# A change to a kernel

A Trainium2 kernel in Tile for eight cores. Each change is traced through the code before it is run; then its result is given, and at the end why.

## The inputs

From the reference program:

~~~python
kernel_name = 'mk_xattn_ffn_d1_seqx_r8_694b48'
~~~

The reference program's inputs, by name, type and shape, before any split over the cores:

~~~text
x: bfloat16 [8, 256, 128]
ctx_2048: bfloat16 [8, 512, 256]
L0_xattn_w_qkv: bfloat16 [384, 128]
L0_xattn_w_proj: bfloat16 [128, 128]
L0_xattn_b_proj: bfloat16 [128]
L0_ffn_conf_w: bfloat16 [8, 128]
L0_ffn_conf_b: bfloat16 [8]
L0_ffn_gate_w: bfloat16 [8, 512, 128]
L0_ffn_up_w: bfloat16 [8, 512, 128]
L0_ffn_down_w: bfloat16 [8, 128, 512]
L0_ffn_wealth: bfloat16 [8]
~~~

## The kernel

This version passes the check below.

~~~python
from concourse import bass, mybir
from concourse.masks import make_identity
F32 = mybir.dt.float32
BF = mybir.dt.bfloat16
ACT = mybir.ActivationFunctionType
ALU = mybir.AluOpType
AX = mybir.AxisListType
ENG = mybir.EngineType
SAFE = 60.0
GROUPS = [list(range(8))]
def input_shard_spec():
    d = ("core_a", "core_b", "hbm")
    return {
        "x": (d, None, None),
        "ctx_2048": (d, None, None),
        "L0_ffn_gate_w": (d, None, None),
        "L0_ffn_up_w": (d, None, None),
        "L0_ffn_down_w": (d, None, None),
    }
def kernel(tc, ins, outs):
    nc = tc.nc
    out = outs[0]
    x, ctx = ins["x"], ins["ctx_2048"]
    NI = 2
    with (
        tc.sbuf_pool(name="const", bufs=1) as cp,
        tc.sbuf_pool(name="work", bufs=3) as wp,
        tc.sbuf_pool(name="pexp", bufs=9) as pp,
        tc.psum_pool(name="psS", bufs=3) as psS,
        tc.psum_pool(name="psA", bufs=2) as psA,
    ):
        x_sb = cp.tile([128, 2, 128], BF, name="x_sb")
        wq_sb = cp.tile([128, 3, 128], BF, name="wq_sb")
        ctx_sb = cp.tile([128, 4, 256], BF, name="ctx_sb")
        nc.sync.dma_start(out=x_sb[:, 0, :], in_=x[0, 0:128, :])
        nc.sync.dma_start(out=wq_sb[:], in_=ins["L0_xattn_w_qkv"][:, :].rearrange("(t p) c -> p t c", p=128))
        nc.sync.dma_start(out=ctx_sb[:], in_=ctx[0].rearrange("(t p) c -> p t c", p=128))
        nc.sync.dma_start(out=x_sb[:, 1, :], in_=x[0, 128:256, :])
        gw_sb = cp.tile([128, 4, 128], BF, name="gw_sb")
        uw_sb = cp.tile([128, 4, 128], BF, name="uw_sb")
        dw_sb = cp.tile([128, 512], BF, name="dw_sb")
        nc.sync.dma_start(out=gw_sb[:], in_=ins["L0_ffn_gate_w"][0].rearrange("(t p) c -> p t c", p=128))
        nc.sync.dma_start(out=uw_sb[:], in_=ins["L0_ffn_up_w"][0].rearrange("(t p) c -> p t c", p=128))
        nc.sync.dma_start(out=dw_sb[:], in_=ins["L0_ffn_down_w"][0])
        wp_sb = cp.tile([128, 128], BF, name="wp_sb")
        nc.sync.dma_start(out=wp_sb[:], in_=ins["L0_xattn_w_proj"][:, :])
        cw_sb = cp.tile([8, 128], BF, name="cw_sb")
        nc.sync.dma_start(out=cw_sb[:], in_=ins["L0_ffn_conf_w"][:, :])
        bp_sb = cp.tile([128, 128], BF, name="bp_sb")
        nc.sync.dma_start(out=bp_sb[:], in_=ins["L0_xattn_b_proj"][:].partition_broadcast(128))
        cb_sb = cp.tile([1, 8], BF, name="cb_sb")
        nc.sync.dma_start(out=cb_sb[:], in_=ins["L0_ffn_conf_b"][:].unsqueeze(0))
        we_sb = cp.tile([128, 8], BF, name="we_sb")
        nc.sync.dma_start(out=we_sb[:], in_=ins["L0_ffn_wealth"][:].partition_broadcast(128))
        with tc.manual_schedule(engines={ENG.PE, ENG.Activation, ENG.DVE, ENG.Pool}):
            ident = cp.tile([128, 128], BF, name="ident")
            maskf = cp.tile([128, 16, 128], BF, name="maskf")
            msk = cp.tile([128, 16], BF, name="msk")
            warm = cp.tile([128, 512], BF, name="warm")
            epst = cp.tile([128, 1], F32, name="epst")
            ones1 = cp.tile([1, 128], BF, name="ones1")
            hwe = cp.tile([128, 8], F32, name="hwe")
            neghalf = cp.tile([128, 1], F32, name="neghalf")
            vx = cp.tile([128, 6, 16, 9], BF, name="vx")
            iota8 = cp.tile([128, 8], F32, name="iota8")
            nc.vector.memset(warm[:], 0.0)
            nc.vector.memset(epst[:], 1e-5)
            nc.gpsimd.memset(msk[:], 1.0)
            nc.gpsimd.affine_select(out=msk[:], in_=msk[:], pattern=[[-8, 16]], base=0, channel_multiplier=1, compare_op=ALU.is_ge, fill=0.0)
            nc.gpsimd.affine_select(out=msk[:], in_=msk[:], pattern=[[8, 16]], base=7, channel_multiplier=-1, compare_op=ALU.is_ge, fill=0.0)
            def mask_piece(i):
                nc.vector.tensor_copy(out=maskf[:, i * 4:i * 4 + 4, :], in_=msk[:, i * 4:i * 4 + 4].unsqueeze(2).to_broadcast([128, 4, 128]))
            make_identity(nc, ident[:])
            nc.gpsimd.memset(neghalf[:], -0.5)
            nc.gpsimd.memset(ones1[:], 1.0)
            nc.gpsimd.memset(vx[:, :, :, 8:9], 1.0)
            nc.gpsimd.iota(iota8[:], pattern=[[1, 8]], base=0, channel_multiplier=0, allow_small_or_imprecise_dtypes=True)
            def ln_stats(src, tag, act=False, mid=()):
                mid = list(mid)
                st = wp.tile([128, 6], F32, name="st", tag="st" + tag)
                mv = wp.tile([128, 2], F32, name="mv", tag="mv" + tag)
                rs = wp.tile([128, 1], F32, name="rs", tag="rs" + tag)
                nc.vector.bn_stats(out=st[:], in_=src)
                if mid:
                    mid.pop(0)()
                nc.vector.bn_aggr(out=mv[:], in_=st[:])
                if act:
                    nc.scalar.activation(out=rs[:], in_=mv[:, 1:2], func=ACT.Sqrt, bias=epst[:])
                    if mid:
                        mid.pop(0)()
                    nc.vector.reciprocal(out=rs[:], in_=rs[:])
                else:
                    nc.vector.tensor_scalar(out=mv[:, 1:2], in0=mv[:, 1:2], scalar1=1e-5, scalar2=None, op0=ALU.add)
                    nc.gpsimd.tensor_tensor(out=rs[:], in0=mv[:, 1:2], in1=neghalf[:], op=ALU.pow)
                    if mid:
                        mid.pop(0)()
                return mv, rs
            def ln_apply(src, dst, mv, rs):
                nc.vector.tensor_scalar(out=dst, in0=src, scalar1=mv[:, 0:1], scalar2=rs[:], op0=ALU.subtract, op1=ALU.mult)
            xn = cp.tile([128, 2, 128], BF, name="xn")
            wqT = cp.tile([128, 3, 128], BF, name="wqT")
            kT = cp.tile([128, 768], BF, name="kT")
            xnT = cp.tile([128, 256], BF, name="xnT")
            qT = cp.tile([128, 256], BF, name="qT")
            qblk = cp.tile([128, 2, 16, 128], BF, name="qblk")
            def warm_up(n):
                ps = psS.tile([128, 2, 512], F32, name="wps", tag="s")
                for i in range(n):
                    nc.tensor.matmul(ps[:, 0, :], warm[:, 0:128], warm[:], start=True, stop=True)
            def xn_transpose(t):
                ps = psA.tile([128, 128], BF, name="pst", tag="a")
                nc.tensor.transpose(ps[:], xn[:, t, :], ident[:])
                nc.vector.tensor_copy(out=xnT[:, t * 128:(t + 1) * 128], in_=ps[:])
            def q_proj(t):
                qk = psA.tile([128, 128], F32, name="qk", tag="a")
                nc.tensor.matmul(qk[:], wqT[:, 0, :], xnT[:, t * 128:(t + 1) * 128], start=True, stop=True)
                nc.vector.tensor_copy(out=qT[:, t * 128:(t + 1) * 128], in_=qk[:])
            def q_block(t, hq, eng):
                eng.tensor_tensor(
                    out=qblk[:, t, hq * 4:hq * 4 + 4, :],
                    in0=qT[:, t * 128:(t + 1) * 128].unsqueeze(1).to_broadcast([128, 4, 128]),
                    in1=maskf[:, hq * 4:hq * 4 + 4, :], op=ALU.mult)
            NOP = lambda: None
            warm_up(6)
            mask_piece(0)
            mask_piece(1)
            mv0, rs0 = ln_stats(x_sb[:, 0, :], "a", True, mid=[NOP, lambda: mask_piece(2)])
            nc.scalar.preload_act_table_set("exp_and_others")
            ln_apply(x_sb[:, 0, :], xn[:, 0, :], mv0, rs0)
            ps = psS.tile([128, 3, 128], BF, name="pst", tag="s")
            for t in range(3):
                nc.tensor.transpose(ps[:, t, :], wq_sb[:, t, :], ident[:])
            nc.vector.tensor_copy(out=wqT[:, 0, :], in_=ps[:, 0, :])
            mask_piece(3)
            xn_transpose(0)
            mv1, rs1 = ln_stats(x_sb[:, 1, :], "a", False)
            psk = psS.tile([128, 4, 128], BF, name="pst", tag="s")
            for t in range(4):
                nc.tensor.transpose(psk[:, t, :], ctx_sb[:, t, 0:128], ident[:])
            nc.scalar.copy(out=kT[:, 0:512], in_=psk[:].rearrange("p a b -> p (a b)"))
            nc.scalar.copy(out=wqT[:, 1:3, :], in_=ps[:, 1:3, :])
            q_proj(0)
            nc.gpsimd.tensor_copy(out=vx[:, 0:4, :, 0:8], in_=ctx_sb[:, :, 128:256].rearrange("p t (h d) -> p t h d", d=8))
            SC = 8 ** -0.5
            x1 = cp.tile([128, 2, 128], F32, name="x1")
            x2 = cp.tile([128, 2, 128], BF, name="x2")
            x2T = cp.tile([128, 256], BF, name="x2T")
            comb = cp.tile([128, 2, 8], F32, name="comb")
            xb = cp.tile([128, 2, 128], F32, name="xb")
            ob = cp.tile([128, 2, 128], BF, name="ob")
            wT = [cp.tile([128, 4, 128], BF, name=f"wT{j}") for j in range(3)]
            wall = [cp.tile([128, 8, 4, 128], BF, name=f"wall{j}") for j in range(3)]
            wpT = cp.tile([128, 128], BF, name="wpT")
            cwT = cp.tile([128, 8], BF, name="cwT")
            sps, pes = {}, {}
            def s_mm(g, mid=None, split=False):
                t, j = divmod(g, 12)
                if split:
                    sp = [psA.tile([128, 512], F32, name="sp1", tag="a") for _ in range(2)]
                    pes[g] = pp.tile([128, 2, 4, 128], BF, name="pe", tag="pe")
                else:
                    sps[g] = sp3 = psS.tile([128, 2, 512], F32, name="sp", tag="s")
                    sp = [sp3[:, b, :] for b in range(2)]
                for b in range(2):
                    kt, hq = divmod(2 * j + b, 4)
                    if mid:
                        mid(hq)
                    r = slice(hq * 32, hq * 32 + 32)
                    nc.tensor.matmul(sp[b][:], kT[r, kt * 128:(kt + 1) * 128],
                                     qblk[r, t, hq * 4:hq * 4 + 4, :].rearrange("p a b -> p (a b)"), start=True, stop=True)
                    if split:
                        nc.scalar.activation(out=pes[g][:, b].rearrange("p b c -> p (b c)"), in_=sp[b][:], func=ACT.Exp, scale=SC)
            def s_exp(g):
                sp = sps.pop(g)
                pes[g] = pe = pp.tile([128, 2, 4, 128], BF, name="pe", tag="pe")
                nc.scalar.activation(out=pe[:].rearrange("p a b c -> p a (b c)"), in_=sp[:], func=ACT.Exp, scale=SC)
            def pv_unit(o, pe, j):
                for b in range(2):
                    u = 2 * j + b
                    kt, hq = u // 4, u % 4
                    for hh in range(4):
                        h = hq * 4 + hh
                        nc.tensor.matmul(o[:, h, :], pe[:, b, hh, :], vx[:, kt, h, :],
                                         start=(u == 0 and hh == 0), stop=(kt == 5), skip_group_check=True)
            def self_x():
                xn_transpose(1)
            def self_kq():
                qk = psA.tile([128, 2, 256], F32, name="qk", tag="a")
                nc.tensor.matmul(qk[:, 0, :], wqT[:, 1, :], xnT[:], start=True, stop=True)
                nc.tensor.matmul(qk[:, 1, 0:128], wqT[:, 0, :], xnT[:, 128:256], start=True, stop=True)
                nc.vector.tensor_copy(out=kT[:, 512:768], in_=qk[:, 0, :])
                nc.vector.tensor_copy(out=qT[:, 128:256], in_=qk[:, 1, 0:128])
            def self_v():
                vs = psA.tile([128, 2, 128], F32, name="vs", tag="a")
                for t in range(2):
                    nc.tensor.matmul(vs[:, t, :], xnT[:, t * 128:(t + 1) * 128], wqT[:, 2, :], start=True, stop=True)
                nc.vector.tensor_copy(out=vx[:, 4:6, :, 0:8], in_=vs[:].rearrange("p t (h d) -> p t h d", d=8))
            def wtrans(j):
                srcw = (gw_sb, uw_sb, dw_sb)[j]
                ps = psA.tile([128, 4, 128], BF, name="pst", tag="a")
                for t in range(4):
                    s = srcw[:, t, :] if j < 2 else srcw[:, t * 128:(t + 1) * 128]
                    nc.tensor.transpose(ps[:, t, :], s, ident[:])
                nc.vector.tensor_copy(out=wT[j][:], in_=ps[:])
            def wgather(j):
                with tc.collective(replica_groups=GROUPS, shared_outs=[wall[j][:]], sems=1) as cc:
                    cc.remote_dma_broadcast_einops(
                        wall[j][:].rearrange("p r a b -> p r (a b)"), wT[j][:].rearrange("p a b -> p (a b)"), remote_sem=cc.sems[0], repeat="R p f -> S p R f")
                    cc.wait_inc(cc.sems[0], 16, acquire=[wall[j][:]])
            def small_trans():
                ps = psA.tile([128, 2, 128], BF, name="pst", tag="a")
                nc.tensor.transpose(ps[:, 0, :], wp_sb[:], ident[:])
                nc.tensor.transpose(ps[:, 1, 0:8], cw_sb[:], ident[0:8, 0:8])
                nc.vector.tensor_copy(out=wpT[:], in_=ps[:, 0, :])
                nc.vector.tensor_copy(out=cwT[:], in_=ps[:, 1, 0:8])
                nc.gpsimd.tensor_scalar(out=hwe[:], in0=we_sb[:], scalar1=0.5, scalar2=None, op0=ALU.mult)
                for t in range(2):
                    nc.gpsimd.tensor_tensor(out=xb[:, t, :], in0=x_sb[:, t, :], in1=bp_sb[:], op=ALU.add)
            def chain(t, o):
                S = {}
                def d0():
                    rd = wp.tile([128, 16], F32, name="rd")
                    nc.vector.reciprocal(out=rd[:], in_=o[:, :, 8])
                    S["a"] = a = wp.tile([128, 16, 8], BF, name="a")
                    nc.vector.tensor_tensor(out=a[:], in0=o[:, :, 0:8], in1=rd[:].unsqueeze(2).to_broadcast([128, 16, 8]), op=ALU.mult)
                def p1():
                    ps = psA.tile([128, 128], BF, name="pst", tag="a")
                    nc.tensor.transpose(ps[:], S["a"][:].rearrange("p h d -> p (h d)"), ident[:])
                    S["aT"] = aT = wp.tile([128, 128], BF, name="aT")
                    nc.vector.tensor_copy(out=aT[:], in_=ps[:])
                def p2a():
                    pj = psA.tile([128, 128], F32, name="pj", tag="a")
                    nc.tensor.matmul(pj[:], aT_fb[:, t * 128:(t + 1) * 128], wpT[:], start=True, stop=False)
                    nc.tensor.matmul(pj[:], S["aT"][:], wpT[:], start=False, stop=True)
                    nc.vector.tensor_tensor(out=x1[:, t, :], in0=pj[:], in1=xb[:, t, :], op=ALU.add)
                    S["st"] = st = wp.tile([128, 6], F32, name="st", tag="stb")
                    nc.vector.bn_stats(out=st[:], in_=x1[:, t, :])
                def p2b():
                    S["mv"] = mv = wp.tile([128, 2], F32, name="mv", tag="mvb")
                    S["rs"] = rs = wp.tile([128, 1], F32, name="rs", tag="rsb")
                    nc.vector.bn_aggr(out=mv[:], in_=S["st"][:])
                    nc.vector.tensor_scalar(out=mv[:, 1:2], in0=mv[:, 1:2], scalar1=1e-5, scalar2=None, op0=ALU.add)
                    nc.gpsimd.tensor_tensor(out=rs[:], in0=mv[:, 1:2], in1=neghalf[:], op=ALU.pow)
                def p2c():
                    ln_apply(x1[:, t, :], x2[:, t, :], S["mv"], S["rs"])
                def p3():
                    ps = psA.tile([128, 128], BF, name="pst", tag="a")
                    nc.tensor.transpose(ps[:], x2[:, t, :], ident[:])
                    nc.vector.tensor_copy(out=x2T[:, t * 128:(t + 1) * 128], in_=ps[:])
                def p4():
                    S["lg"] = lg = psA.tile([128, 8], F32, name="lg", tag="a")
                    nc.tensor.matmul(lg[:], ones1[:], cb_sb[:], start=True, stop=False)
                    nc.tensor.matmul(lg[:], x2T[:, t * 128:(t + 1) * 128], cwT[:], start=False, stop=True)
                def p5():
                    S["z"] = z = wp.tile([128, 8], F32, name="z")
                    nc.scalar.activation(out=z[:], in_=S["lg"][:], func=ACT.Tanh, scale=0.5)
                def p6a():
                    z = S["z"]
                    nc.vector.scalar_tensor_tensor(out=z[:], in0=z[:], scalar=1.0, in1=hwe[:], op0=ALU.add, op1=ALU.mult)
                    S["m8"] = m8 = wp.tile([128, 8], F32, name="m8")
                    nc.vector.max(out=m8[:], in_=z[:])
                def p6b():
                    z, m8 = S["z"], S["m8"]
                    S["dl"] = dl = wp.tile([128, 1], F32, name="dl")
                    nc.vector.tensor_tensor(out=dl[:], in0=m8[:, 0:1], in1=m8[:, 1:2], op=ALU.subtract)
                    i8 = wp.tile([128, 8], mybir.dt.uint32, name="i8")
                    nc.vector.max_index(i8[:], m8[:], z[:])
                    idf = wp.tile([128, 2], F32, name="idf")
                    nc.gpsimd.tensor_copy(out=idf[:], in_=i8[:, 0:2])
                    hot = [wp.tile([128, 8], F32, name=f"hot{i}") for i in range(2)]
                    for i in range(2):
                        nc.gpsimd.tensor_scalar(out=hot[i][:], in0=iota8[:], scalar1=idf[:, i:i + 1], scalar2=0.5, op0=ALU.is_equal, op1=ALU.mult)
                    S["sum"] = sm = wp.tile([128, 8], F32, name="sm")
                    S["dif"] = df = wp.tile([128, 8], F32, name="df")
                    nc.gpsimd.tensor_tensor(out=df[:], in0=hot[0][:], in1=hot[1][:], op=ALU.subtract)
                    nc.gpsimd.tensor_tensor(out=sm[:], in0=hot[0][:], in1=hot[1][:], op=ALU.add)
                def p7a():
                    nc.scalar.activation(out=S["dl"][:], in_=S["dl"][:], func=ACT.Tanh, scale=0.5)
                def p7b():
                    nc.vector.scalar_tensor_tensor(out=comb[:, t, :], in0=S["dif"][:], scalar=S["dl"][:], in1=S["sum"][:], op0=ALU.mult, op1=ALU.add)
                return dict(d0=d0, p1=p1, p2a=p2a, p2b=p2b, p2c=p2c, p3=p3, p4=p4, p5=p5, p6a=p6a, p6b=p6b, p7a=p7a, p7b=p7b)
            def f_gu(t, e):
                gu = psS.tile([128, 2, 4, 128], F32, name="gu", tag="s")
                for half in range(2):
                    for c in range(4):
                        nc.tensor.matmul(gu[:, half, c, :], wall[half][:, e, c, :], x2T[:, t * 128:(t + 1) * 128], start=True, stop=True)
                return gu
            F = {}
            def f_gu_(u):
                F[u] = {"gu": f_gu(*u)}
            def f_silu(u, tanh=False):
                F[u]["sil"] = sil = wp.tile([128, 4, 128], BF, name="sil")
                if tanh:
                    nc.scalar.activation(out=sil[:], in_=F[u]["gu"][:, 0], func=ACT.Tanh, scale=0.5)
                else:
                    nc.scalar.activation(out=sil[:], in_=F[u]["gu"][:, 0], func=ACT.Silu)
            def f_mul(u, tanh=False):
                gu, sil = F[u]["gu"], F[u]["sil"]
                F[u]["hh"] = hh = wp.tile([128, 4, 128], BF, name="hh")
                if tanh:
                    th = wp.tile([128, 4, 128], BF, name="th")
                    nc.vector.scalar_tensor_tensor(out=th[:], in0=sil[:], scalar=1.0, in1=gu[:, 0], op0=ALU.add, op1=ALU.mult)
                    nc.vector.scalar_tensor_tensor(out=hh[:], in0=gu[:, 1], scalar=0.5, in1=th[:], op0=ALU.mult, op1=ALU.mult)
                else:
                    nc.vector.tensor_tensor(out=hh[:], in0=gu[:, 1], in1=sil[:], op=ALU.mult)
            def f_down(u):
                t, e = u
                F[u]["dn"] = dn = psA.tile([128, 128], F32, name="dn", tag="a")
                for c in range(4):
                    nc.tensor.matmul(dn[:], F[u]["hh"][:, c, :], wall[2][:, e, c, :], start=(c == 0), stop=(c == 3))
            def f_acc(u):
                t, e = u
                dn = F.pop(u)["dn"]
                if e < 6:
                    sc = wp.tile([128, 128], F32, name="sc")
                    if t == 1 or e >= NI:
                        nc.scalar.activation(out=sc[:], in_=dn[:], func=ACT.Copy, scale=comb[:, t, e:e + 1])
                    else:
                        nc.vector.tensor_scalar(out=sc[:], in0=dn[:], scalar1=comb[:, t, e:e + 1], scalar2=None, op0=ALU.mult)
                    nc.gpsimd.tensor_tensor(out=x1[:, t, :], in0=sc[:], in1=x1[:, t, :], op=ALU.add)
                else:
                    nc.vector.scalar_tensor_tensor(
                        out=(x1 if e < 7 else ob)[:, t, :], in0=dn[:], scalar=comb[:, t, e:e + 1], in1=x1[:, t, :], op0=ALU.mult, op1=ALU.add)
            every = cp.tile([128, 2, 8, 128], BF, name="every")
            def send(t):
                with tc.collective(replica_groups=GROUPS, shared_outs=[every[:, t]], sems=1) as cc:
                    cc.remote_dma_broadcast_einops(every[:, t], ob[:, t, :], remote_sem=cc.sems[0], repeat="R p f -> S p R f")
                    cc.wait_inc(cc.sems[0], 16, acquire=[every[:, t]])
                nc.sync.dma_start(out=out[:, t * 128:(t + 1) * 128, :].rearrange("b p c -> p b c"), in_=every[:, t])
            sq = cp.tile([128, 1024], BF, name="sq")
            nmax = cp.tile([16, 4], F32, name="nmax")
            okt = cp.tile([16, 2], BF, name="okt")
            flag = cp.tile([1, 1], mybir.dt.int32, name="flag")
            af = cp.tile([128, 2, 16, 8], BF, name="af")
            aT_fb = cp.tile([128, 256], BF, name="aT_fb")
            def sq_ctx():
                nc.vector.tensor_tensor(out=sq[:, 0:512], in0=kT[:, 0:512], in1=kT[:, 0:512], op=ALU.mult)
            def sq_self():
                nc.gpsimd.memset(okt[:, 1:2], 1.0)
                nc.gpsimd.memset(aT_fb[:], 0.0)
                nc.vector.tensor_tensor(out=sq[:, 512:768], in0=kT[:, 512:768], in1=kT[:, 512:768], op=ALU.mult)
                nc.vector.tensor_tensor(out=sq[:, 768:1024], in0=qT[:], in1=qT[:], op=ALU.mult)
            def norm_ctx():
                pn = psA.tile([16, 512], F32, name="pn", tag="a")
                nc.tensor.matmul(pn[:], msk[:], sq[:, 0:512], start=True, stop=True)
                nc.vector.tensor_reduce(out=nmax[:, 0:1], in_=pn[:], axis=AX.X, op=ALU.max)
            def norm_self():
                pn = psA.tile([16, 2, 256], F32, name="pn", tag="a")
                nc.tensor.matmul(pn[:].rearrange("p a b -> p (a b)"), msk[:], sq[:, 512:1024], start=True, stop=True)
                nc.vector.tensor_reduce(out=nmax[:, 1:3], in_=pn[:], axis=AX.X, op=ALU.max)
                nc.vector.tensor_tensor(out=nmax[:, 3:4], in0=nmax[:, 0:1], in1=nmax[:, 1:2], op=ALU.max)
                nc.vector.tensor_tensor(out=nmax[:, 3:4], in0=nmax[:, 3:4], in1=nmax[:, 2:3], op=ALU.mult)
                nc.vector.tensor_scalar(out=okt[:, 0:1], in0=nmax[:, 3:4], scalar1=8.0 * SAFE * SAFE, scalar2=None, op0=ALU.is_le)
            pfs = {}
            def norm_count():
                pfs[0] = pf = psA.tile([1, 1], F32, name="pf", tag="a")
                nc.tensor.matmul(pf[:], okt[:, 0:1], okt[:, 1:2], start=True, stop=True)
            def norm_flag():
                nc.vector.tensor_scalar(out=flag[:], in0=pfs[0][:], scalar1=15.5, scalar2=None, op0=ALU.is_lt)
            def true_max_attention():
                for hq in range(4):
                    q_block(1, hq, nc.vector)
                for t in range(2):
                    with tc.For_i(0, 16) as h:
                        ql = qblk[:, t, bass.ds(h, 1), :].rearrange("p a b -> p (a b)")
                        sp = psS.tile([128, 2, 512], F32, name="sp", tag="s")
                        sf = sp[:].rearrange("p a b -> p (a b)")
                        nc.tensor.matmul(sf[:, 0:512], ql, kT[:, 0:512], start=True, stop=True)
                        nc.tensor.matmul(sf[:, 512:768], ql, kT[:, 512:768], start=True, stop=True)
                        nm = wp.tile([128, 1], F32, name="nm")
                        nc.vector.tensor_reduce(out=nm[:], in_=sf[:, 0:768], axis=AX.X, op=ALU.max)
                        nc.vector.tensor_scalar(out=nm[:], in0=nm[:], scalar1=-SC, scalar2=None, op0=ALU.mult)
                        pq = wp.tile([128, 768], BF, name="pq")
                        nc.scalar.activation(out=pq[:], in_=sf[:, 0:768], func=ACT.Exp, scale=SC, bias=nm[:])
                        pt = psA.tile([128, 6, 128], BF, name="pt", tag="a")
                        for kt in range(6):
                            nc.tensor.transpose(pt[:, kt, :], pq[:, kt * 128:(kt + 1) * 128], ident[:])
                        pT = wp.tile([128, 6, 128], BF, name="pT")
                        nc.vector.tensor_copy(out=pT[:], in_=pt[:])
                        of = sf[:, 768:777]
                        for kt in range(6):
                            nc.tensor.matmul(of, pT[:, kt, :], vx[:, kt, bass.ds(h, 1), :].rearrange("p a b -> p (a b)"), start=(kt == 0), stop=(kt == 5))
                        rf = wp.tile([128, 1], F32, name="rf")
                        nc.vector.reciprocal(out=rf[:], in_=of[:, 8:9])
                        nc.vector.tensor_scalar(out=af[:, t, bass.ds(h, 1), :].rearrange("p a b -> p (a b)"), in0=of[:, 0:8], scalar1=rf[:], scalar2=None, op0=ALU.mult)
                    pt = psA.tile([128, 128], BF, name="pt", tag="a")
                    nc.tensor.transpose(pt[:], af[:, t].rearrange("p h d -> p (h d)"), ident[:])
                    nc.vector.tensor_copy(out=aT_fb[:, t * 128:(t + 1) * 128], in_=pt[:])
                nc.vector.memset(kT[:], 0.0)
                nc.vector.memset(qblk[:], 0.0)
                nc.vector.memset(vx[:, :, :, 0:8], 0.0)
                for pe in pes.values():
                    nc.vector.memset(pe[:], 1.0)
                for o in O.values():
                    nc.vector.memset(o[:], 0.0)
                for sp in sps.values():
                    nc.vector.memset(sp[:], 0.0)
            qb = lambda hq: q_block(0, hq, nc.vector)
            def qb_first(hq):
                qb(hq)
                if hq == 1:
                    ln_apply(x_sb[:, 1, :], xn[:, 1, :], mv1, rs1)
            def qb_one(hq):
                q_block(1, hq, nc.vector)
            def do_if():
                fv = nc.values_load(flag[0:1, 0:1], min_val=0, max_val=1, skip_runtime_bounds_check_because="only whether it is zero is used")
                with tc.If(fv, preferred_fallthrough_block=False):
                    true_max_attention()
            O = {}
            def pv(g):
                t, j = divmod(g, 12)
                if j == 0:
                    O[t] = psA.tile([128, 16, 9], F32, name="o", tag="a")
                pv_unit(O[t], pes.pop(g), j)
            C = {}
            def ch(t, n):
                def f():
                    if t not in C:
                        C[t] = chain(t, O[t])
                    C[t][n]()
                return f
            def fn(f, *a):
                return lambda: f(*a)
            u0, u1, u2, u3 = (0, 0), (0, 1), (0, 2), (0, 3)
            items = {
                0: [self_kq, sq_self],
                1: [norm_ctx],
                2: [norm_self, self_v, fn(wtrans, 0), fn(wgather, 0)],
                3: [fn(pv, 0), fn(pv, 1), norm_count, norm_flag],
                4: [fn(pv, 2), fn(pv, 3)],
                5: [do_if, fn(wtrans, 1), fn(wgather, 1), fn(qb_one, 0), fn(qb_one, 1)],
                6: [fn(pv, 4), fn(pv, 5), fn(wtrans, 2), fn(wgather, 2), fn(qb_one, 2), fn(qb_one, 3)],
                7: [fn(pv, 6)],
                8: [fn(pv, 7), small_trans],
                9: [fn(pv, 8)],
                10: [fn(pv, 9)],
                11: [fn(pv, 10)],
                12: [fn(pv, 11), ch(0, "d0")],
                13: [ch(0, "p1"), fn(pv, 12)],
                14: [ch(0, "p2a"), ch(0, "p2b"), fn(pv, 13)],
                15: [ch(0, "p2c"), fn(pv, 14)],
                16: [fn(pv, 15)],
                17: [ch(0, "p3"), fn(pv, 16)],
                18: [ch(0, "p4"), fn(f_gu_, u0), fn(pv, 17)],
                19: [ch(0, "p5"), fn(f_silu, u0, True), fn(f_mul, u0, True), fn(pv, 18)],
                20: [ch(0, "p6a"), ch(0, "p6b"), fn(pv, 19), fn(f_gu_, u1)],
                21: [ch(0, "p7a"), fn(pv, 20), fn(f_down, u0), ch(0, "p7b"), fn(f_acc, u0)],
                22: [fn(f_silu, u1, True), fn(f_mul, u1, True), fn(pv, 21)],
                23: [fn(pv, 22), fn(f_gu_, u2), fn(f_down, u1), fn(pv, 23), ch(1, "d0"), fn(f_acc, u1)],
            }
            s_mm(0, qb_first, split=True)
            s_mm(1, qb)
            sq_ctx()
            xn_transpose(1)
            s_mm(2)
            for g in range(24):
                if g > 0:
                    s_exp(g)
                if 3 <= g + 2 < 24 and g >= 1:
                    s_mm(g + 2)
                for f in items[g]:
                    f()
            units = [(0, e) for e in range(NI, 8)] + [(1, e) for e in range(8)]
            n = len(units)
            f_silu(units[0])
            f_gu_(units[1])
            ch(1, "p1")()
            f_gu_(units[2])
            pre = {1: ["p2a"]}
            post = {1: ["p2b"], 2: ["p2c"], 3: ["p3"], 4: ["p6a"], 5: ["p6b"], 6: [], 7: ["p7b"]}
            late = {3: "p4"}
            act = {4: "p5", 6: "p7a"}
            for k in range(n + 1):
                if k + 1 < n:
                    f_silu(units[k + 1])
                if k in act:
                    ch(1, act[k])()
                if k < n:
                    for c in pre.get(k, ()):
                        ch(1, c)()
                    f_mul(units[k])
                if k >= 1:
                    f_down(units[k - 1])
                for c in post.get(k, ()):
                    ch(1, c)()
                if k >= 1:
                    f_acc(units[k - 1])
                    if units[k - 1][1] == 7:
                        send(units[k - 1][0])
                    if k + 2 < n:
                        f_gu_(units[k + 2])
                if k in late:
                    ch(1, late[k])()
~~~

## The check

Each version is built for the chip and then run in the instruction-level simulator with its race detector on. The run must end, and the outputs must be finite and agree with the reference within bounds. A version can fail by a data race, a semaphore race, a deadlock, NaN or inf, wrong values, a read of memory that it has not written, or a refusal by the build. The simulator fills memory that was never written with NaN and refuses most reads of bytes that still belong to an earlier tile. Tile gives a tile its slot at its first write; tiles of one tag take their slots in the order in which the code first writes them, while other ready work may be reordered; a deadlock over slots is found when the kernel is built.

## Change 1, to the kernel above

~~~diff
--- before.py
+++ after.py
@@ -21,7 +21,8 @@
     nc = tc.nc
     out = outs[0]
     x, ctx = ins["x"], ins["ctx_2048"]
-    NI = 2
+    NI = 4
+    WARM = range(14, 20)
     with (
         tc.sbuf_pool(name="const", bufs=1) as cp,
         tc.sbuf_pool(name="work", bufs=3) as wp,
@@ -54,7 +55,6 @@
         nc.sync.dma_start(out=we_sb[:], in_=ins["L0_ffn_wealth"][:].partition_broadcast(128))
         with tc.manual_schedule(engines={ENG.PE, ENG.Activation, ENG.DVE, ENG.Pool}):
             ident = cp.tile([128, 128], BF, name="ident")
-            maskf = cp.tile([128, 16, 128], BF, name="maskf")
             msk = cp.tile([128, 16], BF, name="msk")
             warm = cp.tile([128, 512], BF, name="warm")
             epst = cp.tile([128, 1], F32, name="epst")
@@ -65,12 +65,12 @@
             iota8 = cp.tile([128, 8], F32, name="iota8")
             nc.vector.memset(warm[:], 0.0)
             nc.vector.memset(epst[:], 1e-5)
+            wqm = cp.tile([128, 544], BF, name="wqm")
+            nc.vector.memset(wqm[:], 0.0)
+            make_identity(nc, ident[:])
             nc.gpsimd.memset(msk[:], 1.0)
             nc.gpsimd.affine_select(out=msk[:], in_=msk[:], pattern=[[-8, 16]], base=0, channel_multiplier=1, compare_op=ALU.is_ge, fill=0.0)
             nc.gpsimd.affine_select(out=msk[:], in_=msk[:], pattern=[[8, 16]], base=7, channel_multiplier=-1, compare_op=ALU.is_ge, fill=0.0)
-            def mask_piece(i):
-                nc.vector.tensor_copy(out=maskf[:, i * 4:i * 4 + 4, :], in_=msk[:, i * 4:i * 4 + 4].unsqueeze(2).to_broadcast([128, 4, 128]))
-            make_identity(nc, ident[:])
             nc.gpsimd.memset(neghalf[:], -0.5)
             nc.gpsimd.memset(ones1[:], 1.0)
             nc.gpsimd.memset(vx[:, :, :, 8:9], 1.0)
@@ -102,7 +102,7 @@
             kT = cp.tile([128, 768], BF, name="kT")
             xnT = cp.tile([128, 256], BF, name="xnT")
             qT = cp.tile([128, 256], BF, name="qT")
-            qblk = cp.tile([128, 2, 16, 128], BF, name="qblk")
+            qblk = cp.tile([128, 2, 4, 128], BF, name="qblk")
             def warm_up(n):
                 ps = psS.tile([128, 2, 512], F32, name="wps", tag="s")
                 for i in range(n):
@@ -111,35 +111,33 @@
                 ps = psA.tile([128, 128], BF, name="pst", tag="a")
                 nc.tensor.transpose(ps[:], xn[:, t, :], ident[:])
                 nc.vector.tensor_copy(out=xnT[:, t * 128:(t + 1) * 128], in_=ps[:])
-            def q_proj(t):
-                qk = psA.tile([128, 128], F32, name="qk", tag="a")
-                nc.tensor.matmul(qk[:], wqT[:, 0, :], xnT[:, t * 128:(t + 1) * 128], start=True, stop=True)
-                nc.vector.tensor_copy(out=qT[:, t * 128:(t + 1) * 128], in_=qk[:])
-            def q_block(t, hq, eng):
-                eng.tensor_tensor(
-                    out=qblk[:, t, hq * 4:hq * 4 + 4, :],
-                    in0=qT[:, t * 128:(t + 1) * 128].unsqueeze(1).to_broadcast([128, 4, 128]),
-                    in1=maskf[:, hq * 4:hq * 4 + 4, :], op=ALU.mult)
+            def q_block(t, ps, fills):
+                for j in range(4):
+                    nc.tensor.matmul(ps(j), wqm[:, j * 128:(j + 1) * 128], xnT[:, t * 128:(t + 1) * 128], start=True, stop=True)
+                fills()
             NOP = lambda: None
             warm_up(6)
-            mask_piece(0)
-            mask_piece(1)
-            mv0, rs0 = ln_stats(x_sb[:, 0, :], "a", True, mid=[NOP, lambda: mask_piece(2)])
+            mv0, rs0 = ln_stats(x_sb[:, 0, :], "a", True)
             nc.scalar.preload_act_table_set("exp_and_others")
-            ln_apply(x_sb[:, 0, :], xn[:, 0, :], mv0, rs0)
             ps = psS.tile([128, 3, 128], BF, name="pst", tag="s")
             for t in range(3):
                 nc.tensor.transpose(ps[:, t, :], wq_sb[:, t, :], ident[:])
-            nc.vector.tensor_copy(out=wqT[:, 0, :], in_=ps[:, 0, :])
-            mask_piece(3)
-            xn_transpose(0)
-            mv1, rs1 = ln_stats(x_sb[:, 1, :], "a", False)
+            ln_apply(x_sb[:, 0, :], xn[:, 0, :], mv0, rs0)
+            nc.vector.tensor_copy(
+                out=wqm[:].rearrange("p (j x) -> p j x", x=136)[:, :, 0:128].rearrange("p j (a b) -> p j a b", b=32)[:, :, :, 0:8],
+                in_=ps[:, 0, :].rearrange("p (a j d) -> p j a d", j=4, d=8))
             psk = psS.tile([128, 4, 128], BF, name="pst", tag="s")
             for t in range(4):
                 nc.tensor.transpose(psk[:, t, :], ctx_sb[:, t, 0:128], ident[:])
             nc.scalar.copy(out=kT[:, 0:512], in_=psk[:].rearrange("p a b -> p (a b)"))
-            nc.scalar.copy(out=wqT[:, 1:3, :], in_=ps[:, 1:3, :])
-            q_proj(0)
+            xn_transpose(0)
+            psq = psS.tile([128, 2, 512], F32, name="psq", tag="s")
+            def q_fill0():
+                for b, e in ((0, nc.vector.tensor_copy), (1, nc.scalar.copy)):
+                    e(out=qblk[:, 0, 2 * b:2 * b + 2, :], in_=psq[:, b, 0:256].rearrange("p (j c) -> p j c", c=128))
+            q_block(0, lambda j: psq[:, j // 2, (j % 2) * 128:(j % 2) * 128 + 128], q_fill0)
+            nc.vector.tensor_copy(out=wqT[:], in_=ps[:])
+            mv1, rs1 = ln_stats(x_sb[:, 1, :], "a", False)
             nc.gpsimd.tensor_copy(out=vx[:, 0:4, :, 0:8], in_=ctx_sb[:, :, 128:256].rearrange("p t (h d) -> p t h d", d=8))
             SC = 8 ** -0.5
             x1 = cp.tile([128, 2, 128], F32, name="x1")
@@ -153,23 +151,16 @@
             wpT = cp.tile([128, 128], BF, name="wpT")
             cwT = cp.tile([128, 8], BF, name="cwT")
             sps, pes = {}, {}
-            def s_mm(g, mid=None, split=False):
+            def s_mm(g):
                 t, j = divmod(g, 12)
-                if split:
-                    sp = [psA.tile([128, 512], F32, name="sp1", tag="a") for _ in range(2)]
-                    pes[g] = pp.tile([128, 2, 4, 128], BF, name="pe", tag="pe")
-                else:
-                    sps[g] = sp3 = psS.tile([128, 2, 512], F32, name="sp", tag="s")
-                    sp = [sp3[:, b, :] for b in range(2)]
+                sps[g] = sp = psS.tile([128, 2, 512], F32, name="sp", tag="s")
+                if g in WARM:
+                    nc.tensor.matmul(sp[:, 0, :], warm[:, 0:128], warm[:], start=True, stop=True)
                 for b in range(2):
                     kt, hq = divmod(2 * j + b, 4)
-                    if mid:
-                        mid(hq)
                     r = slice(hq * 32, hq * 32 + 32)
-                    nc.tensor.matmul(sp[b][:], kT[r, kt * 128:(kt + 1) * 128],
-                                     qblk[r, t, hq * 4:hq * 4 + 4, :].rearrange("p a b -> p (a b)"), start=True, stop=True)
-                    if split:
-                        nc.scalar.activation(out=pes[g][:, b].rearrange("p b c -> p (b c)"), in_=sp[b][:], func=ACT.Exp, scale=SC)
+                    nc.tensor.matmul(sp[:, b, :], kT[r, kt * 128:(kt + 1) * 128],
+                                     qblk[r, t, :, :].rearrange("p a b -> p (a b)"), start=True, stop=True)
             def s_exp(g):
                 sp = sps.pop(g)
                 pes[g] = pe = pp.tile([128, 2, 4, 128], BF, name="pe", tag="pe")
@@ -187,9 +178,12 @@
             def self_kq():
                 qk = psA.tile([128, 2, 256], F32, name="qk", tag="a")
                 nc.tensor.matmul(qk[:, 0, :], wqT[:, 1, :], xnT[:], start=True, stop=True)
-                nc.tensor.matmul(qk[:, 1, 0:128], wqT[:, 0, :], xnT[:, 128:256], start=True, stop=True)
+                nc.tensor.matmul(qk[:, 1, :], wqT[:, 0, :], xnT[:], start=True, stop=True)
                 nc.vector.tensor_copy(out=kT[:, 512:768], in_=qk[:, 0, :])
-                nc.vector.tensor_copy(out=qT[:, 128:256], in_=qk[:, 1, 0:128])
+                nc.vector.tensor_copy(out=qT[:], in_=qk[:, 1, :])
+            def self_q1():
+                psq = psA.tile([128, 4, 128], F32, name="psq", tag="a")
+                q_block(1, lambda j: psq[:, j, :], lambda: nc.vector.tensor_copy(out=qblk[:, 1], in_=psq[:]))
             def self_v():
                 vs = psA.tile([128, 2, 128], F32, name="vs", tag="a")
                 for t in range(2):
@@ -358,11 +352,11 @@
             def norm_flag():
                 nc.vector.tensor_scalar(out=flag[:], in0=pfs[0][:], scalar1=15.5, scalar2=None, op0=ALU.is_lt)
             def true_max_attention():
-                for hq in range(4):
-                    q_block(1, hq, nc.vector)
                 for t in range(2):
                     with tc.For_i(0, 16) as h:
-                        ql = qblk[:, t, bass.ds(h, 1), :].rearrange("p a b -> p (a b)")
+                        ql_t = wp.tile([128, 128], BF, name="ql")
+                        nc.vector.tensor_tensor(out=ql_t[:], in0=qT[:, t * 128:(t + 1) * 128], in1=msk[:, bass.ds(h, 1)].to_broadcast([128, 128]), op=ALU.mult)
+                        ql = ql_t[:]
                         sp = psS.tile([128, 2, 512], F32, name="sp", tag="s")
                         sf = sp[:].rearrange("p a b -> p (a b)")
                         nc.tensor.matmul(sf[:, 0:512], ql, kT[:, 0:512], start=True, stop=True)
@@ -395,13 +389,6 @@
                     nc.vector.memset(o[:], 0.0)
                 for sp in sps.values():
                     nc.vector.memset(sp[:], 0.0)
-            qb = lambda hq: q_block(0, hq, nc.vector)
-            def qb_first(hq):
-                qb(hq)
-                if hq == 1:
-                    ln_apply(x_sb[:, 1, :], xn[:, 1, :], mv1, rs1)
-            def qb_one(hq):
-                q_block(1, hq, nc.vector)
             def do_if():
                 fv = nc.values_load(flag[0:1, 0:1], min_val=0, max_val=1, skip_runtime_bounds_check_because="only whether it is zero is used")
                 with tc.If(fv, preferred_fallthrough_block=False):
@@ -421,55 +408,52 @@
                 return f
             def fn(f, *a):
                 return lambda: f(*a)
-            u0, u1, u2, u3 = (0, 0), (0, 1), (0, 2), (0, 3)
+            us = [(0, e) for e in range(8)]
             items = {
-                0: [self_kq, sq_self],
-                1: [norm_ctx],
-                2: [norm_self, self_v, fn(wtrans, 0), fn(wgather, 0)],
-                3: [fn(pv, 0), fn(pv, 1), norm_count, norm_flag],
-                4: [fn(pv, 2), fn(pv, 3)],
-                5: [do_if, fn(wtrans, 1), fn(wgather, 1), fn(qb_one, 0), fn(qb_one, 1)],
-                6: [fn(pv, 4), fn(pv, 5), fn(wtrans, 2), fn(wgather, 2), fn(qb_one, 2), fn(qb_one, 3)],
-                7: [fn(pv, 6)],
+                0: [lambda: ln_apply(x_sb[:, 1, :], xn[:, 1, :], mv1, rs1), fn(wtrans, 0), fn(wgather, 0), self_x],
+                1: [fn(wtrans, 1), fn(wgather, 1), self_kq],
+                2: [fn(wtrans, 2), fn(wgather, 2), sq_ctx, sq_self, self_q1],
+                3: [norm_ctx, self_v],
+                4: [norm_self, fn(pv, 0), fn(pv, 1)],
+                5: [fn(pv, 2), fn(pv, 3), norm_count, norm_flag],
+                6: [fn(pv, 4)],
+                7: [do_if, fn(pv, 5), fn(pv, 6)],
                 8: [fn(pv, 7), small_trans],
                 9: [fn(pv, 8)],
                 10: [fn(pv, 9)],
                 11: [fn(pv, 10)],
                 12: [fn(pv, 11), ch(0, "d0")],
-                13: [ch(0, "p1"), fn(pv, 12)],
-                14: [ch(0, "p2a"), ch(0, "p2b"), fn(pv, 13)],
-                15: [ch(0, "p2c"), fn(pv, 14)],
-                16: [fn(pv, 15)],
-                17: [ch(0, "p3"), fn(pv, 16)],
-                18: [ch(0, "p4"), fn(f_gu_, u0), fn(pv, 17)],
-                19: [ch(0, "p5"), fn(f_silu, u0, True), fn(f_mul, u0, True), fn(pv, 18)],
-                20: [ch(0, "p6a"), ch(0, "p6b"), fn(pv, 19), fn(f_gu_, u1)],
-                21: [ch(0, "p7a"), fn(pv, 20), fn(f_down, u0), ch(0, "p7b"), fn(f_acc, u0)],
-                22: [fn(f_silu, u1, True), fn(f_mul, u1, True), fn(pv, 21)],
-                23: [fn(pv, 22), fn(f_gu_, u2), fn(f_down, u1), fn(pv, 23), ch(1, "d0"), fn(f_acc, u1)],
+                13: [ch(0, "p1"), fn(pv, 12), ch(0, "p2a"), ch(0, "p2b")],
+                14: [ch(0, "p2c"), fn(pv, 13)],
+                15: [ch(0, "p3"), fn(pv, 14), ch(0, "p4"), fn(f_gu_, us[0])],
+                16: [ch(0, "p5"), fn(f_silu, us[0], True), ch(0, "p6a"), fn(f_mul, us[0], True), ch(0, "p6b"), fn(pv, 15)],
+                17: [ch(0, "p7a"), fn(f_gu_, us[1]), fn(pv, 16), ch(0, "p7b"), fn(f_down, us[0]), fn(f_acc, us[0])],
+                18: [fn(f_silu, us[1], True), fn(f_mul, us[1], True), fn(pv, 17)],
+                19: [fn(f_gu_, us[2]), fn(pv, 18), fn(f_down, us[1]), fn(f_acc, us[1])],
+                20: [fn(f_silu, us[2], True), fn(f_mul, us[2], True), fn(pv, 19)],
+                21: [fn(f_gu_, us[3]), fn(pv, 20), fn(f_down, us[2]), fn(f_acc, us[2])],
+                22: [fn(f_silu, us[3], True), fn(f_mul, us[3], True), fn(pv, 21)],
+                23: [fn(pv, 22), fn(f_gu_, us[4]), fn(pv, 23), ch(1, "d0"), fn(f_down, us[3]), fn(f_acc, us[3])],
             }
-            s_mm(0, qb_first, split=True)
-            s_mm(1, qb)
-            sq_ctx()
-            xn_transpose(1)
-            s_mm(2)
+            s_mm(0)
+            s_mm(1)
             for g in range(24):
-                if g > 0:
-                    s_exp(g)
-                if 3 <= g + 2 < 24 and g >= 1:
+                s_exp(g)
+                if g + 2 < 24:
                     s_mm(g + 2)
                 for f in items[g]:
                     f()
             units = [(0, e) for e in range(NI, 8)] + [(1, e) for e in range(8)]
             n = len(units)
             f_silu(units[0])
+            ch(1, "p1")()
             f_gu_(units[1])
-            ch(1, "p1")()
+            ch(1, "p2a")()
             f_gu_(units[2])
-            pre = {1: ["p2a"]}
-            post = {1: ["p2b"], 2: ["p2c"], 3: ["p3"], 4: ["p6a"], 5: ["p6b"], 6: [], 7: ["p7b"]}
-            late = {3: "p4"}
-            act = {4: "p5", 6: "p7a"}
+            pre = {}
+            post = {0: ["p2b"], 1: ["p2c"], 2: ["p3"], 4: ["p6a"], 5: ["p6b"], 6: ["p7b"]}
+            late = {2: "p4"}
+            act = {3: "p5", 6: "p7a"}
             for k in range(n + 1):
                 if k + 1 < n:
                     f_silu(units[k + 1])
~~~

### Trace

1. Diff in order.
 - `NI = 4` (was 2) shifts the `units` list; `WARM = range(14, 20)` is new.
 - `maskf` and `mask_piece` go; `wqm` [128, 544] BF is added and zeroed on DVE; `make_identity` moves ahead of `msk`.
 - `qblk` shrinks to [128, 2, 4, 128]; `q_proj` goes; `q_block` becomes four matmuls and a fill callback.
 - The prologue is reordered: `wqm` is filled from `ps`, and `psq` takes a slot of psS tag "s".
 - `s_mm` loses `split` and `mid`, and gains a warm matmul into `sp[:, 0, :]`.
 - `self_kq` writes all of `qT`; `self_q1` is new on psA tag "a".
 - The fallback builds `ql_t` from `qT` and `msk`.
 - `items` is rescheduled, and the tail tables `pre`, `post`, `late`, `act` change.

2. Does `wqm` put each head where it belongs? The write hits element j*136 + a*32 + d, with d in 0..7. The slice `wqm[:, j * 128:(j + 1) * 128]` sees it at a*32 + j*8 + d, whose maximum is 96 + 24 + 7 = 127, so it stays inside slice j. The source `"p (a j d) -> p j a d"` gives head h = 4a + j, and 8h + d is the same column. All other elements are zero from the memset. Thus `qblk[r, t, j]`, with r the 32 rows of hq, holds only head 4hq + j, matching h = hq*4 + hh in `pv_unit`. Both copy operands have three free dims. The mapping is right.

3. Is the `psq` fill sound? j = 0, 1 land in bank 0 columns 0..255, and j = 2, 3 in bank 1. Every matmul has start and stop, so cleared bits cost nothing. DVE reads bank 0 and ScalarE reads bank 1, after all four. `self_q1` uses one bank of 512 fp32 and one DVE copy. PSUM reads may convert to BF in SBUF. Closed.

4. Names and their writers: `wqT` is copied after `q_block(0, ...)`, before `self_kq` in item 1. `xnT[:, 128:256]` comes from `self_x` in item 0, after the `ln_apply` there; `mv1, rs1` are computed in the prologue. `kT[:, 512:768]` and `qT` come from item 1, before `sq_self` in item 2 and `s_mm(8)`, the first with kt = 4. `nmax[:, 0:1]` (item 3) precedes `norm_self` (item 4). `qblk[:, 1]` (item 2) precedes `s_mm(12)` at g = 10. `vx[:, 4:6]` (item 3) precedes `pv(8)`. All are written first.

5. Can psS tag "s" (3 slots) deadlock? Prologue: wps, ps, psk, psq; psq reuses the slot of wps, and all reads of ps precede `s_mm(0)`. At g = 16, after `s_exp(16)`, live are gu of us[0], sps 17 and sps 18: three. `f_mul` frees gu in that item. Items 17/18, 19/20, 21/22 repeat this. After item 23 live are gu of us[4], then units[1] and units[2]: three; k = 0 frees the first, and `f_gu_(units[3])` comes only at k = 1. No slot is needed while three are held.

6. And psA tag "a" (2 slots)? `O[0]` lives from item 4 to `d0` in item 12, with every other tile read out before the next. Item 13: p1's tile is read, then `O[1]` is born, then pj. lg of p4 (item 15) lives to p5 in item 16 with only `O[1]` beside it. Tail k = 2: dn of units[1] and p3's tile are both live, then both are freed before `late` allocates lg, read at k = 3 by p5. No cycle.

7. WARM: the warm matmul and the real one both start on bank 0 of the same tile, both on TensorE. MATMULs complete in program order, per the Trainium skill's TensorE page, so the real one overwrites. Harmless.

8. Fallback at g = 7: sps 8 and 9 are live, leaving one psS slot; `O[0]` leaves one psA slot. `O[0]` has had pv 0..4, so all head columns carry set bits and the zeroed tile accumulates properly. `ql_t` uses `qT`, complete by then. The four-head `qblk` is no longer indexed by h there. This holds.

9. t = 0 of the FFN: `comb[:, 0]` is written by p7b in item 17, before `f_acc` of us[0] in the same item. Good.

10. Tail with NI = 4: `units` is 0:(0,4), 1:(0,5), 2:(0,6), 3:(0,7), 4:(1,0), up to 11:(1,7), so n = 12. When is `comb[:, 1]` written? Only p7b writes it, via `out=comb[:, t, :]`, and `6: ["p7b"]` puts that at k = 6. When is it first read? `f_acc(units[k - 1])` with units[4] = (1, 0) runs at k = 5.

11. Run by hand. k = 3: p5. k = 4: post p6a, `f_acc((0,7))`, send(0). k = 5: `f_mul(units[5])`, `f_down((1,0))`, post p6b, then `f_acc((1,0))`: t == 1 selects `nc.scalar.activation(out=sc[:], in_=dn[:], func=ACT.Copy, scale=comb[:, t, e:e + 1])`, reading `comb[:, 1, 0:1]`. k = 6: p7a, then p7b. In the old tables units[6] was (1,0), read at k = 7 after post p7b of the same k. Now the read is one trip early.

12. Does anything else fill those bytes? `comb` is a bufs=1 const tile with no memset, and chain 0 writes only `comb[:, 0, :]`. Could scheduling move p7b ahead? ScalarE's queue runs in order and p7a itself follows this `activation` on ScalarE; the later write is ordered after the read as a WAR. So the read of unwritten bytes is certain. NaN would then enter `sc` and `x1[:, 1, :]`.

13. Remaining tail: p3 at k = 2 precedes `f_gu_(units[4])` in the same k, so `x2T` of t = 1 is written. p2a and p2b precede p2c.

14. Weighing: no space, slot or ordering fault turned up. The certain fault is the ScalarE read of `comb[:, 1, 0:1]` at k = 5, before p7b at k = 6. It is first met as a read of never-written memory; NaN in the output would only be its consequence. The forecast is failure of that kind.

Verdict before the run: it reads memory that it has not written, or goes out of bounds (chance of passing: 4 in 100).

### Result

The version read memory that it had not written, or went out of bounds.

~~~text
concourse.bass_interp.WorkerFailure: Worker process crashed during simulation: 1 (exit code 1), 2 (exit code 1), 3 (exit code 1), 4 (exit code 1), 5 (exit code 1), 6 (exit code 1), 7 (exit code 1), 8 (exit code 1)
Worker 1 raised RuntimeError: Attempt to read data for sbuf tensor comb_213 (id: 42) accessed memory that's uninitialized
(The other workers' errors are in this exception's `raised`, and on stderr.)
~~~

## Trying a fix

Steps 10 to 12 found this fault: the message's `comb_213` is the `comb` tile whose `comb[:, 1, 0:1]` `f_acc((1, 0))` reads at k = 5, while `p7b` stands at k = 6. Advancing `p6a`, `p6b`, `p7a` and `p7b` one trip each supplies the write and keeps `NI = 4`.

~~~diff
--- before.py
+++ after.py
@@ -452,7 +452,7 @@
             f_gu_(units[2])
             pre = {}
-            post = {0: ["p2b"], 1: ["p2c"], 2: ["p3"], 4: ["p6a"], 5: ["p6b"], 6: ["p7b"]}
+            post = {0: ["p2b"], 1: ["p2c"], 2: ["p3"], 3: ["p6a"], 4: ["p6b"], 5: ["p7b"]}
             late = {2: "p4"}
-            act = {3: "p5", 6: "p7a"}
+            act = {3: "p5", 5: "p7a"}
             for k in range(n + 1):
                 if k + 1 < n:
~~~

At k = 3 `p5` fills `z` before `p6a`; at k = 4 `p6b` writes `dl`, `dif` and `sum`; at k = 5 `p7a` and `p7b` run before `f_acc((1, 0))`. `lg` still lives from the end of k = 2 to `p5`, and no PSUM tile moves, so no slot count changes. What remains is a second fault in the rewritten prologue or fallback that the first one hid; none shows in the code. Chance of passing: 87 in 100.

The patched version passed the check.

The run confirms that the message is gone and that all printed lines pass together; the patched version was not run on a chip. The patch cures the fault: `p7b` now writes `comb[:, 1, :]` at k = 5, ahead of `f_acc((1, 0))` in the same trip. It gives up no part of the change, only one trip of distance per moved step. The two edited tables were tested together, not alone.

## Why change 1 failed

The deciding rule is the check's refusal of reads of memory that was never written; the order comes from the code.

Before the change `NI = 2` made (1, 0) `units[6]`, with its `f_acc` at k = 7, where `7: ["p7b"]` ran just before it. With `NI = 4` the unit moved up by two trips, `p7b` by only one.

A chip would be harmed, by the code: expert 0 of t = 1 would be scaled by whatever bytes lay there, a wrong result without an error (not run).

The trace in hindsight. The forecast was right. Steps 10 and 11 decided it by setting the `f_acc` of (1, 0) against `p7b`; step 12 excluded any other writer and any reordering. Their numbers hold on a recount: n is 12, the old read fell at k = 7, and the gap is one trip.

The pass of the patched version, which differs from the failing one only in `post` and `act`, supports steps 5 and 6: the build found no slot cycle. It shows nothing about a chip for the warm matmul of step 7.

To carry over. When a constant such as `NI` changes the length of a work list whose side steps are keyed by loop index, recompute for each side step the trip that writes its result and the first trip that reads it, down to the per-half columns of a shared tile like `comb`.
